# A change to a kernel

A Trainium2 kernel in Tile for eight cores. Each change is traced through the code before it is run; then its result is given, and at the end why.

## The inputs

From the reference program:

~~~python
kernel_name = 'mk_flamingo_gated_d1_seqx_r8_ee8ec2'
~~~

The reference program's inputs, by name, type and shape, before any split over the cores:

~~~text
x: bfloat16 [32, 128, 128]
ctx_1024: bfloat16 [32, 128, 128]
g_xattn: bfloat16 [1]
g_ffn: bfloat16 [1]
L0_xattn_Wqkv: bfloat16 [128, 384]
L0_xattn_bqkv: bfloat16 [384]
L0_xattn_Wqkv_aux: bfloat16 [128, 384]
L0_xattn_bqkv_aux: bfloat16 [384]
L0_xattn_Wo: bfloat16 [128, 128]
L0_xattn_bo: bfloat16 [128]
L0_xattn_g: bfloat16 [16]
L0_ffn_gate_w: bfloat16 [64, 128]
L0_ffn_gate_bias: bfloat16 [64]
L0_ffn_We_gate: bfloat16 [64, 128, 64]
L0_ffn_We_up: bfloat16 [64, 128, 64]
L0_ffn_We_down: bfloat16 [64, 64, 128]
L0_ffn_Ws_gate: bfloat16 [128, 64]
L0_ffn_Ws_up: bfloat16 [128, 64]
L0_ffn_Ws_down: bfloat16 [64, 128]
~~~

## The kernel

This version passes the check below.

~~~python
from contextlib import ExitStack, nullcontext
import concourse.bass as bass
import concourse.tile as tile
from concourse import mybir
from concourse.kernels.custom_comms.operand import get_peer_info
from concourse.libnrt import ArmIdentity
ACT = mybir.ActivationFunctionType
ALU = mybir.AluOpType
AX = mybir.AxisListType
ENG = mybir.EngineType
F32 = mybir.dt.float32
BF = mybir.dt.bfloat16
I32 = mybir.dt.int32
NB = 4
H = 16
DH = 8
D = 128
E = 64
NP = 32
NH = 2
HB = NB // NH
SCALE = 1.0 / (DH ** 0.5)
def input_shard_spec():
    c = ("core_a", "core_b", "hbm")
    return {"x": (c, None, None), "ctx_1024": (c, None, None)}
def _root_of(arm, n):
    want = arm.logical - arm.logical % 8
    base = int(arm) - int(arm) % 8
    for k in range(base, base + 8):
        a = ArmIdentity(k, n=n)
        if a.logical == want:
            return a
    raise AssertionError
def kernel(tc: tile.TileContext, ins: dict, outs: list) -> None:
    nc = tc.nc
    out = outs[0]
    ctx = ExitStack()
    with ctx:
        ctx.enter_context(nc.allow_low_precision(reason="bf16 operands"))
        cst = ctx.enter_context(tc.sbuf_pool(name="cst", bufs=1))
        wrk = ctx.enter_context(tc.sbuf_pool(name="wrk", bufs=2))
        moe = ctx.enter_context(tc.sbuf_pool(name="moe", bufs=6))
        hmp = ctx.enter_context(tc.sbuf_pool(name="hmp", bufs=14))
        dram = ctx.enter_context(tc.tile_pool(name="dram", bufs=1, space=bass.MemoryType.DRAM))
        pm = ctx.enter_context(tc.psum_pool(name="pm", bufs=2))
        cur = {}
        def open_pool(kind):
            if "cm" in cur:
                cur.pop("cm").__exit__(None, None, None)
            if kind:
                cur["n"] = cur.get("n", 0) + 1
                cur["cm"] = tc.psum_pool(name=f"pbig{cur['n']}", bufs=3 if kind == "att" else 6, reuse_waits="tile")
                cur["pool"] = cur["cm"].__enter__()
        open_pool("att")
        def big():
            return cur["pool"].tile([128, 2, 512], F32, name="big", tag="big")
        def bank():
            return cur["pool"].tile([128, 512], F32, name="bank", tag="bank")
        def misc(shape, dt=F32):
            return pm.tile(shape, dt, name="misc", tag="m")
        x_sb = cst.tile([128, NH, 2, D], BF, name="x_sb")
        c_sb = cst.tile([128, NH, 2, D], BF, name="c_sb")
        wq = cst.tile([128, 384], BF, name="wq")
        wa = cst.tile([128, 384], BF, name="wa")
        bcol = cst.tile([128, 2, 2], BF, name="bcol")
        bv = cst.tile([128, 2, D], BF, name="bv")
        bo = cst.tile([128, D], BF, name="bo")
        wo = cst.tile([128, D], BF, name="wo")
        gw = cst.tile([64, D], BF, name="gw")
        gb = cst.tile([128, E], BF, name="gb")
        gh = cst.tile([128, H], BF, name="gh")
        gx = cst.tile([128, 2], BF, name="gx")
        wg = cst.tile([128, E + 2, 64], BF, name="wg")
        wu = cst.tile([128, E + 2, 64], BF, name="wu")
        wd = cst.tile([128, NP + 1, D], BF, name="wd")
        def tok(ap):
            return ap.rearrange("b t d -> (b t) d").rearrange("(h p i) d -> p h (i d)", h=NH, i=2)
        def flat(t, h):
            return t[:, h].rearrange("p i d -> p (i d)")
        xin, cin = tok(ins["x"][:, :, :]), tok(ins["ctx_1024"][:, :, :])
        nc.sync.dma_start(out=flat(x_sb, 0), in_=xin[:, 0])
        nc.scalar.dma_start(out=c_sb[:].rearrange("p h i d -> p h (i d)"), in_=cin)
        nc.sync.dma_start(out=wq[:], in_=ins["L0_xattn_Wqkv"][:, :])
        nc.scalar.dma_start(out=wa[:], in_=ins["L0_xattn_Wqkv_aux"][:, :])
        for s, n in enumerate(("L0_xattn_bqkv", "L0_xattn_bqkv_aux")):
            nc.sync.dma_start(out=bcol[:, s, :], in_=ins[n][0:256].rearrange("(c p) -> p c", p=128))
        nc.sync.dma_start(out=gh[:], in_=ins["L0_xattn_g"][None, :].to_broadcast([128, H]))
        nc.sync.dma_start(out=flat(x_sb, 1), in_=xin[:, 1])
        nc.sync.dma_start(out=gx[:, 0:1], in_=ins["g_xattn"][None, :].to_broadcast([128, 1]))
        nc.sync.dma_start(out=gx[:, 1:2], in_=ins["g_ffn"][None, :].to_broadcast([128, 1]))
        for s, n in enumerate(("L0_xattn_bqkv", "L0_xattn_bqkv_aux")):
            nc.sync.dma_start(out=bv[:, s, :], in_=ins[n][256:384][None, :].to_broadcast([128, D]))
        nc.sync.dma_start(out=gw[:], in_=ins["L0_ffn_gate_w"][:, :])
        nc.sync.dma_start(out=bo[:], in_=ins["L0_xattn_bo"][None, :].to_broadcast([128, D]))
        nc.sync.dma_start(out=wo[:], in_=ins["L0_xattn_Wo"][:, :])
        nc.sync.dma_start(out=gb[:], in_=ins["L0_ffn_gate_bias"][None, :].to_broadcast([128, E]))
        nc.sync.dma_start(out=wg[:, E, :], in_=ins["L0_ffn_Ws_gate"][:, :])
        nc.sync.dma_start(out=wu[:, E, :], in_=ins["L0_ffn_Ws_up"][:, :])
        nc.sync.dma_start(out=wd[0:64, NP, :], in_=ins["L0_ffn_Ws_down"][:, :])
        for q in range(4):
            es = slice(q * 16, (q + 1) * 16)
            ps = slice(q * 8, (q + 1) * 8)
            nc.sync.dma_start(out=wg[:, es, :], in_=ins["L0_ffn_We_gate"][es, :, :].rearrange("e h f -> h e f"))
            nc.sync.dma_start(out=wu[:, es, :], in_=ins["L0_ffn_We_up"][es, :, :].rearrange("e h f -> h e f"))
            nc.sync.dma_start(out=wd[:, ps, :],
                              in_=ins["L0_ffn_We_down"][es, :, :].rearrange("(p two) f h -> (two f) p h", two=2))
        identb = cst.tile([128, 128], BF, name="identb")
        identf = cst.tile([128, 128], F32, name="identf")
        nc.vector.memset(identb[:], 0.0)
        mhalf = cst.tile([128, 2], F32, name="mhalf")
        nc.vector.memset(mhalf[:], -0.5)
        nc.gpsimd.affine_select(out=identb[:], in_=identb[:], compare_op=ALU.not_equal, fill=1.0, base=0,
                                pattern=[[-1, 128]], channel_multiplier=1)
        pidx = cst.tile([128, 1], I32, name="pidx")
        nc.gpsimd.iota(pidx[:], pattern=[[0, 1]], base=0, channel_multiplier=1)
        nc.gpsimd.memset(wg[:, E + 1, :], 0.0)
        nc.gpsimd.memset(wu[:, E + 1, :], 0.0)
        nc.gpsimd.memset(wd[64:128, NP, :], 0.0)
        jidx = cst.tile([128, 1], I32, name="jidx")
        jf = cst.tile([128, 1], F32, name="jf")
        jm = cst.tile([128, 4], BF, name="jm")
        warm = cst.tile([128, 1], F32, name="warm")
        nc.scalar.activation(warm[:], mhalf[:, 0:1], ACT.Exp)
        xnT = cst.tile([128, NB, 128], BF, name="xnT")
        cT = cst.tile([128, NB, 128], BF, name="cT")
        qbd = cst.tile([128, NB, 4, 128], BF, name="qbd")
        kT = cst.tile([128, 2, NB, 128], BF, name="kT")
        vau = cst.tile([128, 2, NB, H, DH + 1], BF, name="vau")
        xb = cst.tile([128, NH, 2, D], F32, name="xb")
        x1 = cst.tile([128, NH, 2, D], F32, name="x1")
        xhT = cst.tile([128, NH, 2, 128], BF, name="xhT")
        cwb = cst.tile([128, NH, NP, 256], BF, name="cwb")
        fin = cst.tile([128, NH, 2, D], BF, name="fin")
        every = cst.tile([128, 8, NH, 256], BF, name="every")
        for s in range(2):
            nc.vector.memset(vau[:, s, :, :, DH], 1.0)
        bcf = cst.tile([128, 2, 2], F32, name="bcf")
        gt = cst.tile([128, H], F32, name="gt")
        gate = cst.tile([128, 2, H], F32, name="gate")
        tg = cst.tile([128, 2], F32, name="tg")
        def ln_stats(src):
            st = wrk.tile([128, 2, 6], F32, name="st", tag="st")
            mv = wrk.tile([128, 2, 2], F32, name="mv", tag="mv")
            ve = wrk.tile([128, 2], F32, name="ve", tag="ve")
            rs = wrk.tile([128, 2], F32, name="rs", tag="rs")
            for i in range(2):
                nc.vector.bn_stats(st[:, i, :], src[:, i, :])
            for i in range(2):
                nc.vector.bn_aggr(mv[:, i, :], st[:, i, :])
            nc.vector.tensor_scalar(ve[:], mv[:, :, 1], 1e-5, None, op0=ALU.add)
            nc.gpsimd.tensor_tensor(rs[:], ve[:], mhalf[:], op=ALU.pow)
            return mv, rs
        def ln_apply(src, dst, mv, rs):
            for i in range(2):
                nc.vector.tensor_scalar(dst[:, i, :], src[:, i, :], mv[:, i, 0:1], rs[:, i:i + 1],
                                        op0=ALU.subtract, op1=ALU.mult)
        def t2(ap):
            return ap.rearrange("p (b t) -> p b t", b=HB)
        def evac_t(engine, dst, pt, h):
            o = dst[:, 2 * h:2 * h + 2, :].rearrange("d b (i p) -> d i b p", i=2)
            engine(o, pt[:].rearrange("d i (b p) -> d i b p", b=2))
        def transpose2(src, ident, dt):
            pt = misc([128, 2, 128], dt)
            for i in range(2):
                nc.tensor.transpose(pt[:, i, :], src[:, i, :], ident[:])
            return pt
        def project(src, w, h, with_q):
            bs = slice(2 * h, 2 * h + 2)
            ps = big()
            if with_q:
                nc.tensor.matmul(ps[:, 0, 0:256], lhsT=w[:, 0:128], rhs=src[:, bs, :], start=True, stop=True)
            nc.tensor.matmul(ps[:, 0, 256:512], lhsT=w[:, 128:256], rhs=src[:, bs, :], start=True, stop=True)
            for b in range(HB):
                nc.tensor.matmul(ps[:, 1, b * 128:(b + 1) * 128], lhsT=src[:, 2 * h + b, :], rhs=w[:, 256:384],
                                 start=True, stop=True)
            return ps
        def evac_v(k, h, ps):
            nc.vector.tensor_tensor(vau[:, k, 2 * h:2 * h + 2, :, 0:DH],
                                    ps[:, 1, 0:256].rearrange("p (b h d) -> p b h d", b=HB, h=H),
                                    gate[:, k, :].unsqueeze(1).unsqueeze(3).to_broadcast([128, HB, H, DH]), op=ALU.mult)
        def evac_k(k, h, ps, act):
            o, i = kT[:, k, 2 * h:2 * h + 2, :], t2(ps[:, 0, 256:512])
            if act:
                nc.scalar.activation(o, i, ACT.Identity, bias=bcf[:, k, 1:2])
            else:
                nc.vector.tensor_scalar(o, i, bcf[:, k, 1:2], None, op0=ALU.add)
        def evac_q(ps):
            qT = wrk.tile([128, 2, 128], BF, name="qT", tag="qT")
            nc.vector.tensor_scalar(qT[:], t2(ps[:, 0, 0:256]), bcf[:, 0, 0:1], None, op0=ALU.add)
            return qT
        def mask_q(b, qT):
            nc.vector.tensor_tensor(qbd[:, b], qT[:, b % 2].unsqueeze(1).to_broadcast([128, 4, 128]),
                                    jm[:].unsqueeze(2).to_broadcast([128, 4, 128]), op=ALU.mult)
        def project_second(mv, rs):
            xn = wrk.tile([128, 2, D], BF, name="xn", tag="xn")
            ln_apply(x_sb[:, 1], xn, mv, rs)
            yield from hold(3)
            pt = transpose2(xn, identb, BF)
            evac_t(nc.vector.tensor_copy, xnT, pt, 1)
            yield from hold(1)
            ps = project(xnT, wq, 1, True)
            qT = evac_q(ps)
            evac_k(0, 1, ps, False)
            evac_v(0, 1, ps)
            mask_q(2, qT)
            yield
            mask_q(3, qT)
        rcp = cst.tile([128, NB, 2 * H], F32, name="rcp")
        atT = {}
        units = [(b, k, c) for b in range(NB) for k in (1, 0) for c in range(2)]
        sps, es, ts, ots = {}, {}, {}, {}
        last_e = {}
        def scores(n):
            if n >= len(units):
                return
            b, k, c = units[n]
            sps[n] = big()
            for m in range(2):
                r = slice(32 * (2 * c + m), 32 * (2 * c + m) + 32)
                nc.tensor.matmul(sps[n][:, m, :], lhsT=kT[r, k, b, :], rhs=qbd[r, b, :, :], start=True, stop=True)
        def exps(n):
            last_e[0] = es[n] = moe.tile([128, 8, 128], BF, name="e", tag="e")
            nc.scalar.activation(es[n][:], sps.pop(n)[:].rearrange("p a n -> p (a n)"), ACT.Exp)
        def values(n):
            b, k, c = units[n]
            if b not in ots:
                ots[b] = misc([128, 2, H, DH + 1])
            o = ots[b]
            e = es.pop(n)
            for m in range(8):
                hd = 8 * c + m
                nc.tensor.matmul(o[:, k, hd, :], lhsT=e[:, m, :], rhs=vau[:, k, b, hd, :], start=True, stop=True)
            if n % 4 == 3:
                normalize(b, o)
        def normalize(b, o):
            ts[b] = wrk.tile([128, 2, H * DH], F32, name="t", tag="t")
            of = o[:].rearrange("p s h e -> p (s h) e")
            with tc.high_priority():
                nc.vector.reciprocal(rcp[:, b, :], of[:, :, DH])
                nc.vector.tensor_tensor(ts[b][:].rearrange("p s (h d) -> p (s h) d", d=DH), of[:, :, 0:DH],
                                        rcp[:, b, :].unsqueeze(2).to_broadcast([128, 2 * H, DH]), op=ALU.mult)
        def urgent(h):
            return nullcontext() if h == 0 else tc.high_priority(offset=250)
        def combine(b):
            h, k2 = divmod(b, HB)
            if k2 == 0:
                atT[h] = wrk.tile([128, 2, 128], BF, name="atT", tag="atT")
            t = ts.pop(b)
            at = wrk.tile([128, D], BF, name="at", tag="at")
            with urgent(h):
                nc.vector.tensor_tensor(at[:], t[:, 0], t[:, 1], op=ALU.add)
            yield from hold(2)
            pt = misc([128, 128], BF)
            with urgent(h):
                nc.tensor.transpose(pt[:], at[:], identb[:])
                nc.vector.tensor_copy(atT[h][:, :, k2 * 64:(k2 + 1) * 64], pt[:].rearrange("c (i p) -> c i p", i=2))
            yield from hold(1)
            if k2 == HB - 1:
                outproj(h)
                yield
                yield from route(h)
        flag = cst.tile([1, 1], I32, name="flag")
        def check_range():
            n = NB * 2 * H
            r = rcp[:].rearrange("p b h -> p (b h)")
            lo = wrk.tile([128, n], F32, name="lo", tag="lo")
            nc.vector.tensor_scalar(lo[:], r, 1e20, None, op0=ALU.is_le)
            ok = wrk.tile([128, n], F32, name="ok", tag="ok")
            cnt = wrk.tile([128, 1], F32, name="cnt", tag="cnt")
            nc.vector.scalar_tensor_tensor(ok[:], r, 1e-30, lo[:], op0=ALU.is_ge, op1=ALU.mult, accum_out=cnt[:])
            cb = wrk.tile([128, 2], BF, name="cb", tag="cb")
            nc.vector.tensor_copy(cb[:, 0:1], cnt[:])
            nc.vector.memset(cb[:, 1:2], 1.0)
            pt = misc([1, 1])
            nc.tensor.matmul(pt[:], lhsT=cb[:, 0:1], rhs=cb[:, 1:2], start=True, stop=True)
            nc.vector.tensor_copy(flag[:], pt[:])
        def safe_attention(b):
            o = misc([128, 2, H, DH + 1])
            for k in range(2):
                for i in range(4):
                    r = slice(32 * i, 32 * i + 32)
                    st = big()
                    for j in range(4):
                        nc.tensor.matmul(st[:, 0, j * 128:(j + 1) * 128], lhsT=qbd[r, b, j, :], rhs=kT[r, k, b, :],
                                         start=True, stop=True)
                    sv = st[:, 0, :].rearrange("p (j k) -> p j k", j=4)
                    mx = wrk.tile([128, 4], F32, name="mx", tag="mx")
                    nc.vector.tensor_reduce(mx[:], sv, op=ALU.max, axis=AX.X)
                    sh = wrk.tile([128, 4, 128], F32, name="sh", tag="sh")
                    nc.vector.tensor_tensor(sh[:], sv, mx[:].unsqueeze(2).to_broadcast([128, 4, 128]), op=ALU.subtract)
                    e = wrk.tile([128, 4, 128], BF, name="eq", tag="eq")
                    nc.scalar.activation(e[:], sh[:], ACT.Exp)
                    pt = misc([128, 4, 128], BF)
                    for j in range(4):
                        nc.tensor.transpose(pt[:, j, :], e[:, j, :], identb[:])
                    et = wrk.tile([128, 4, 128], BF, name="et", tag="et")
                    nc.vector.tensor_copy(et[:], pt[:])
                    for j in range(4):
                        nc.tensor.matmul(o[:, k, 4 * i + j, :], lhsT=et[:, j, :], rhs=vau[:, k, b, 4 * i + j, :],
                                         start=True, stop=True)
            normalize(b, o)
        def hold(k):
            for _ in range(k):
                yield
        def outproj(h):
            pw = misc([128, 2, D])
            with urgent(h):
                for i in range(2):
                    nc.tensor.matmul(pw[:, i, :], lhsT=atT[h][:, i, :], rhs=wo[:], start=True, stop=True)
                nc.vector.scalar_tensor_tensor(x1[:, h], pw[:], tg[:, 0:1], xb[:, h], op0=ALU.mult, op1=ALU.add)
        act_open = [False, False]
        nd = [0]
        routed = [False, False]
        def route(h):
            xf = wrk.tile([128, HB, D], F32, name="xf", tag="xf")
            with urgent(h):
                mv, rs = ln_stats(x1[:, h])
            yield
            with urgent(h):
                ln_apply(x1[:, h], xf, mv, rs)
            yield from hold(4)
            pt = misc([128, HB, 128])
            xl = wrk.tile([128, HB, 128], BF, name="xl", tag="xl")
            with urgent(h):
                for i in range(HB):
                    nc.tensor.transpose(pt[:, i, :], xf[:, i, :], identf[:])
                nc.vector.tensor_copy(xhT[:, h], pt[:])
                nc.vector.tensor_tensor(xl[:], pt[:], xhT[:, h], op=ALU.subtract)
            yield from hold(2)
            pl = misc([128, HB, E])
            with urgent(h):
                for i in range(HB):
                    nc.tensor.matmul(pl[:, i, :], lhsT=xhT[:, h, i, :], rhs=gwT[:], start=True, stop=False)
                    nc.tensor.matmul(pl[:, i, :], lhsT=xl[:, i, :], rhs=gwT[:], start=False, stop=True)
            sg = wrk.tile([128, HB, E], F32, name="sg", tag="sg")
            while not act_open[h]:
                yield
            th = wrk.tile([128, HB, E], F32, name="th", tag="th")
            nc.scalar.activation(th[:], pl[:], ACT.Tanh, scale=0.5)
            yield
            sc = wrk.tile([128, HB, E], F32, name="sc", tag="sc")
            gs = wrk.tile([128, HB, 8], F32, name="gs", tag="gs")
            g8 = wrk.tile([128, HB, 8, 8], F32, name="g8", tag="g8")
            t8 = wrk.tile([128, HB, 8], F32, name="t8", tag="t8")
            gm = wrk.tile([128, HB, 8], F32, name="gm", tag="gm")
            mk = wrk.tile([128, HB, E], F32, name="mk", tag="mk")
            m8 = wrk.tile([128, HB, 8], F32, name="m8", tag="m8")
            w = wrk.tile([128, HB, E], F32, name="w", tag="w")
            den = wrk.tile([128, HB], F32, name="den", tag="den")
            rd = wrk.tile([128, HB], F32, name="rd", tag="rd")
            wb = wrk.tile([128, HB, E], BF, name="wb", tag="wb")
            nc.gpsimd.tensor_scalar(sg[:], th[:], 0.5, 0.5, op0=ALU.mult, op1=ALU.add)
            two = range(HB)
            with (tc.high_priority() if h == 0 else urgent(h)):
                for i in two:
                    nc.vector.scalar_tensor_tensor(sc[:, i], th[:, i], 0.5, gbf[:], op0=ALU.mult, op1=ALU.add)
                for i in two:
                    for g in range(8):
                        nc.vector.max(g8[:, i, g, :], sc[:, i, g * 8:(g + 1) * 8])
                for i in two:
                    nc.vector.tensor_tensor(gs[:, i], g8[:, i, :, 0], g8[:, i, :, 1], op=ALU.add)
                for i in two:
                    nc.vector.max(t8[:, i], gs[:, i])
                for i in two:
                    nc.vector.tensor_tensor(gm[:, i], gs[:, i], t8[:, i, 3:4].to_broadcast([128, 8]), op=ALU.is_ge)
                for i in two:
                    nc.vector.tensor_scalar(gm[:, i], gm[:, i], 1e30, -1e30, op0=ALU.mult, op1=ALU.add)
                for i in two:
                    nc.vector.tensor_tensor(mk[:, i].rearrange("p (g e) -> p g e", g=8), sc[:, i].rearrange("p (g e) -> p g e", g=8),
                                            gm[:, i].unsqueeze(2).to_broadcast([128, 8, 8]), op=ALU.add)
                for i in two:
                    nc.vector.max(m8[:, i], mk[:, i])
                for i in two:
                    nc.vector.scalar_tensor_tensor(w[:, i], mk[:, i], m8[:, i, 7:8], sg[:, i],
                                                   op0=ALU.is_ge, op1=ALU.mult, accum_out=den[:, i:i + 1])
                for i in two:
                    nc.vector.tensor_scalar(rd[:, i:i + 1], den[:, i:i + 1], 1e-20, 0.4, op0=ALU.add, op1=ALU.mult)
                for i in two:
                    nc.vector.reciprocal(rd[:, i:i + 1], rd[:, i:i + 1])
                for i in two:
                    nc.vector.tensor_scalar(wb[:, i], w[:, i], rd[:, i:i + 1], None, op0=ALU.mult)
            yield from hold(5)
            pt = misc([64, HB, 128], BF)
            wT = wrk.tile([64, HB * 128], BF, name="wT", tag="wT")
            with urgent(h):
                for i in range(HB):
                    nc.tensor.transpose(pt[:, i, :], wb[:, i, :], identb[:])
                nc.vector.tensor_copy(wT[:], pt[:].rearrange("e b t -> e (b t)"))
            nd[0] += 1
            wdr = dram.tile([E, HB * 128], BF, name=f"wdr{nd[0]}")
            nc.sync.dma_start(out=wdr[:], in_=wT[:])
            for lo, hi in ((0, 2), (2, 8), (8, 18), (18, 32)):
                for two in range(2):
                    src = wdr[:].rearrange("(p two) t -> two p t", two=2)[two, lo:hi, :]
                    nc.sync.dma_start(out=cwb[two * 64:two * 64 + 64, h, lo:hi, :],
                                      in_=src.unsqueeze(0).to_broadcast([64, hi - lo, HB * 128]))
            routed[h] = True
        NG = NP // 2 + 1
        glist = [(h, g) for h in range(NH) for g in range(NG)]
        gus, ss, us, hms = {}, {}, {}, {}
        ybox = []
        def pairs_of(g):
            return (NP,) if g == 0 else (2 * g - 2, 2 * g - 1)
        def gate_up(n):
            if n >= len(glist):
                return
            h, g = glist[n]
            gus[n] = (bank(), bank())
            for t, w in ((0, wg), (1, wu)):
                for k, p in enumerate(pairs_of(g)):
                    nc.tensor.matmul(gus[n][t][:, k * 256:(k + 1) * 256],
                                     lhsT=w[:, 2 * p:2 * p + 2, :].rearrange("h e f -> h (e f)"),
                                     rhs=xhT[:, h], start=True, stop=True)
        def silu_mul(n, copy, pool=False):
            h, g = glist[n]
            w = 256 * len(pairs_of(g))
            gu = gus.pop(n)
            s = moe.tile([128, 512], BF, name="s", tag="s")
            nc.scalar.activation(s[:, 0:w], gu[0][:, 0:w], ACT.Silu)
            uin = gu[1][:, 0:w]
            if copy:
                uc = moe.tile([128, 512], BF, name="uc", tag="uc")
                nc.scalar.copy(uc[:, 0:w], uin)
                uin = uc[:, 0:w]
            us[n] = hmp.tile([128, 512], BF, name="u", tag="u")
            (nc.gpsimd if pool else nc.vector).tensor_tensor(us[n][:, 0:w], uin, s[:, 0:w], op=ALU.mult)
        def weigh(n, pool):
            h, g = glist[n]
            if g == 0:
                hms[n] = us.pop(n)
                return
            hms[n] = hmp.tile([128, 512], BF, name="hm", tag="hm")
            p = pairs_of(g)[0]
            eng = nc.gpsimd if pool else nc.vector
            eng.tensor_tensor(hms[n][:], us.pop(n)[:], cwb[:, h, p:p + 2, :].rearrange("p k t -> p (k t)"), op=ALU.mult)
        def down(n):
            h, g = glist[n]
            if not ybox:
                ybox.append(misc([128, NH, 2, D]))
            y = ybox[0]
            hm = hms.pop(n)
            prs = pairs_of(g)
            for k, p in enumerate(prs):
                for i in range(2):
                    nc.tensor.matmul(y[:, h, i, :], lhsT=hm[:, k * 256 + i * 128:k * 256 + (i + 1) * 128], rhs=wd[:, p, :],
                                     start=n == 0 and k == 0 and i == 0, stop=g == NG - 1 and k == 1, skip_group_check=True)
            if g == NG - 1:
                nc.vector.scalar_tensor_tensor(fin[:, h], y[:, h], tg[:, 1:2], x1[:, h], op0=ALU.mult, op1=ALU.add)
        gwT = cst.tile([128, E], BF, name="gwT")
        gbf = cst.tile([128, E], F32, name="gbf")
        def prepare():
            nc.gpsimd.tensor_copy(identf[:], identb[:])
            nc.gpsimd.tensor_scalar(gbf[:], gb[:], 0.5, None, op0=ALU.add)
            ptg = misc([128, E], BF)
            nc.tensor.transpose(ptg[:], gw[:], identb[0:64, 0:64])
            nc.vector.tensor_copy(gwT[:], ptg[:])
            bg = cst.tile([128, 2, D], F32, name="bg")
            for s in range(2):
                nc.gpsimd.tensor_tensor(bg[:, s, :].rearrange("p (h d) -> p h d", d=DH),
                                        bv[:, s, :].rearrange("p (h d) -> p h d", d=DH),
                                        gate[:, s, :].unsqueeze(2).to_broadcast([128, H, DH]), op=ALU.mult)
            yield
            bs = cst.tile([128, D], BF, name="bs")
            nc.gpsimd.tensor_tensor(bs[:], bg[:, 0], bg[:, 1], op=ALU.add)
            yield
            yield
            pt = misc([128, 128], BF)
            nc.tensor.transpose(pt[:], bs[:], identb[:])
            bT = cst.tile([128, 128], BF, name="bT")
            nc.vector.tensor_copy(bT[:], pt[:])
            yield
            pc = misc([128, D])
            nc.tensor.matmul(pc[:], lhsT=bT[:], rhs=wo[:], start=True, stop=True)
            crow = cst.tile([128, D], F32, name="crow")
            nc.vector.tensor_tensor(crow[:], pc[:], bo[:], op=ALU.add)
            nc.vector.tensor_scalar(crow[:], crow[:], tg[:, 0:1], None, op0=ALU.mult)
            for h in range(NH):
                nc.gpsimd.tensor_tensor(xb[:, h], x_sb[:, h], crow[:].unsqueeze(1).to_broadcast([128, 2, D]), op=ALU.add)
        n_arm = 128
        with tc.collective(replica_groups=[list(range(8))], shared_outs=[every[:]], sems=NH) as cc:
            def ship():
                ovs = [out[:, :, :].rearrange("(r b) t d -> r (b t) d", r=8)[:, h * 256:(h + 1) * 256, :]
                       .rearrange("r (p i) d -> p r (i d)", i=2) for h in range(NH)]
                for arm in tc.SwitchCoreId([ENG.Pool, ENG.SP], n=n_arm):
                    root = _root_of(arm, n_arm)
                    rank = arm.logical % 8
                    if rank:
                        pi = get_peer_info(arm.pa, root.pa)
                        for h in range(NH):
                            cc.remote_dma(every[:, rank, h, :], flat(fin, h), remote_sem=cc.sems[h],
                                          pid=pi.peer_pid, routing_id=pi.peer_routing_id, dma_engine_mask=pi.peer_dma_mask)
                    else:
                        total = 0
                        for k in range(int(arm) - int(arm) % 8, int(arm) - int(arm) % 8 + 8):
                            a = ArmIdentity(k, n=n_arm)
                            if k != int(arm):
                                total += bin(get_peer_info(a.pa, root.pa).peer_dma_mask).count("1")
                        cc.wait_entry_barrier(synchronizes=[every[:]])
                        for h in range(NH):
                            nc.sync.dma_start(out=ovs[h][:, 0], in_=flat(fin, h))
                            cc.wait_inc(cc.sems[h], total, acquire=[every[:, :, h, :]])
                            nc.sync.dma_start(out=ovs[h][:, 1:8], in_=every[:, 1:8, h, :])
            jobs = []
            def step():
                for j in list(jobs):
                    try:
                        next(j)
                    except StopIteration:
                        jobs.remove(j)
            with tc.manual_schedule(engines={ENG.Activation, ENG.DVE, ENG.Pool, ENG.PE}):
                l0 = ln_stats(x_sb[:, 0])
                nc.vector.tensor_scalar(jidx[:], pidx[:], 3, 3, op0=ALU.logical_shift_right, op1=ALU.bitwise_and)
                nc.vector.tensor_copy(jf[:], jidx[:])
                for j in range(4):
                    nc.vector.tensor_scalar(jm[:, j:j + 1], jf[:], float(j), SCALE, op0=ALU.is_equal, op1=ALU.mult)
                evac_t(nc.scalar.copy, cT, transpose2(c_sb[:, 0], identb, BF), 0)
                pc0 = project(cT, wa, 0, False)
                evac_t(nc.scalar.copy, cT, transpose2(c_sb[:, 1], identb, BF), 1)
                xn0 = wrk.tile([128, 2, D], BF, name="xn", tag="xn")
                ln_apply(x_sb[:, 0], xn0, *l0)
                nc.vector.tensor_copy(bcf[:], bcol[:])
                nc.scalar.activation(gt[:], gh[:], ACT.Tanh, scale=0.5)
                evac_k(1, 0, pc0, True)
                evac_t(nc.vector.tensor_copy, xnT, transpose2(xn0, identb, BF), 0)
                px = project(xnT, wq, 0, True)
                pc1 = project(cT, wa, 1, False)
                evac_k(1, 1, pc1, True)
                for k in range(2):
                    nc.vector.tensor_scalar(gate[:, k, :], gt[:], k - 0.5, 0.5, op0=ALU.mult, op1=ALU.add)
                evac_v(1, 0, pc0)
                qT0 = evac_q(px)
                evac_k(0, 0, px, True)
                nc.scalar.activation(tg[:], gx[:], ACT.Tanh)
                mask_q(0, qT0)
                scores(0)
                evac_v(0, 0, px)
                l1 = ln_stats(x_sb[:, 1])
                evac_v(1, 1, pc1)
                mask_q(1, qT0)
                scores(1)
            with tc.manual_schedule(engines={ENG.Activation}):
                jobs.append(project_second(*l1))
                for n in range(len(units)):
                    scores(n + 2)
                    exps(n)
                    step()
                    if n >= 1:
                        values(n - 1)
                    if n >= 4 and n % 4 == 0:
                        jobs.append(combine(n // 4 - 1))
                    if n == 3:
                        jobs.append(prepare())
                    step()
                values(len(units) - 1)
            open_pool("moe")
            with tc.manual_schedule(engines={ENG.Activation}):
                nc.scalar.activation(warm[:], last_e[0][:, 0, 0:1], ACT.Silu)
                act_open[0] = True
                jobs.append(combine(NB - 1))
                while not routed[0]:
                    step()
                gate_up(0)
                gate_up(1)
                CL, DL = 5, 7
                on_pool = (2, 4, 6, 8, 10, 12, 14, 16, 19, 21, 23, 25, 27, 29)
                mul_on_pool = (1, 2, 3, 5, 6, 7, 9)
                NT = len(glist)
                for n in range(NT + DL):
                    gate_up(n + 2)
                    if n == 20:
                        check_range()
                    if n == 8:
                        act_open[1] = True
                    if n < NT:
                        silu_mul(n, n in mul_on_pool or (n % 2 == 1 and n < NT - 2), n in mul_on_pool)
                    step()
                    if 0 <= n - CL < NT:
                        m = n - CL
                        weigh(m, m in on_pool)
                    if 0 <= n - DL < NT:
                        down(n - DL)
                    step()
                open_pool(None)
            nok = nc.values_load(flag[0:1, 0:1], engines=[ENG.PE, ENG.Activation, ENG.DVE, ENG.Pool, ENG.SP],
                                 min_val=0, max_val=NB * 2 * H * 128)
            with tc.If(nok < NB * 2 * H * 128, preferred_fallthrough_block=False):
                open_pool("att")
                for b in range(NB):
                    safe_attention(b)
                    for _ in combine(b):
                        pass
                open_pool("moe")
                ybox.clear()
                for n in range(len(glist)):
                    gate_up(n)
                    silu_mul(n, False)
                    weigh(n, False)
                    down(n)
                open_pool(None)
            ship()
~~~

## The check

Each version is built for the chip and then run in the instruction-level simulator with its race detector on. The run must end, and the outputs must be finite and agree with the reference within bounds. A version can fail by a data race, a semaphore race, a deadlock, NaN or inf, wrong values, a read of memory that it has not written, or a refusal by the build. The simulator fills memory that was never written with NaN and refuses most reads of bytes that still belong to an earlier tile. Tile gives a tile its slot at its first write; tiles of one tag take their slots in the order in which the code first writes them, while other ready work may be reordered; a deadlock over slots is found when the kernel is built. The race detector takes semaphore waits and drains, with what follows from them, as order. Queue order serves between TensorE's matmuls and transposes, except in the row-tile case below; on another engine it does not order a compute instruction's write after an earlier compute instruction's read, whatever the distance. It also counts as data races, when nothing orders them, two engines on one PSUM bank and 32-partition quadrant, reads included; two matmuls from different row tiles of one tiling mode into one bank and quadrant; and two Pool instructions in which different Q7 cores both read or both write the same 16 partitions, the cores being counted from each operand's start partition. A wait on an engine's compute instruction covers its earlier compute instructions. Most reads of SBUF or PSUM bytes last written under another tensor's name are refused, padding included.

## Change 1, to the kernel above

~~~diff
--- before.py
+++ after.py
@@ -42,7 +42,7 @@
         moe = ctx.enter_context(tc.sbuf_pool(name="moe", bufs=6))
         hmp = ctx.enter_context(tc.sbuf_pool(name="hmp", bufs=14))
         dram = ctx.enter_context(tc.tile_pool(name="dram", bufs=1, space=bass.MemoryType.DRAM))
-        pm = ctx.enter_context(tc.psum_pool(name="pm", bufs=2))
+        pm = ctx.enter_context(tc.psum_pool(name="pm", bufs=1))
         cur = {}
         def open_pool(kind):
             if "cm" in cur:
@@ -56,8 +56,8 @@
             return cur["pool"].tile([128, 2, 512], F32, name="big", tag="big")
         def bank():
             return cur["pool"].tile([128, 512], F32, name="bank", tag="bank")
-        def misc(shape, dt=F32):
-            return pm.tile(shape, dt, name="misc", tag="m")
+        def misc(shape, dt=F32, tag="m"):
+            return pm.tile(shape, dt, name="misc", tag=tag)
         x_sb = cst.tile([128, NH, 2, D], BF, name="x_sb")
         c_sb = cst.tile([128, NH, 2, D], BF, name="c_sb")
         wq = cst.tile([128, 384], BF, name="wq")
@@ -159,8 +159,8 @@
         def evac_t(engine, dst, pt, h):
             o = dst[:, 2 * h:2 * h + 2, :].rearrange("d b (i p) -> d i b p", i=2)
             engine(o, pt[:].rearrange("d i (b p) -> d i b p", b=2))
-        def transpose2(src, ident, dt):
-            pt = misc([128, 2, 128], dt)
+        def transpose2(src, ident, dt, tag="m"):
+            pt = misc([128, 2, 128], dt, tag)
             for i in range(2):
                 nc.tensor.transpose(pt[:, i, :], src[:, i, :], ident[:])
             return pt
@@ -224,7 +224,7 @@
         def values(n):
             b, k, c = units[n]
             if b not in ots:
-                ots[b] = misc([128, 2, H, DH + 1])
+                ots[b] = misc([128, 2, H, DH + 1], tag="o")
             o = ots[b]
             e = es.pop(n)
             for m in range(8):
@@ -275,7 +275,7 @@
             nc.tensor.matmul(pt[:], lhsT=cb[:, 0:1], rhs=cb[:, 1:2], start=True, stop=True)
             nc.vector.tensor_copy(flag[:], pt[:])
         def safe_attention(b):
-            o = misc([128, 2, H, DH + 1])
+            o = misc([128, 2, H, DH + 1], tag="o")
             for k in range(2):
                 for i in range(4):
                     r = slice(32 * i, 32 * i + 32)
@@ -436,7 +436,7 @@
         def down(n):
             h, g = glist[n]
             if not ybox:
-                ybox.append(misc([128, NH, 2, D]))
+                ybox.append(misc([128, NH, 2, D], tag="o"))
             y = ybox[0]
             hm = hms.pop(n)
             prs = pairs_of(g)
@@ -515,7 +515,7 @@
                     nc.vector.tensor_scalar(jm[:, j:j + 1], jf[:], float(j), SCALE, op0=ALU.is_equal, op1=ALU.mult)
                 evac_t(nc.scalar.copy, cT, transpose2(c_sb[:, 0], identb, BF), 0)
                 pc0 = project(cT, wa, 0, False)
-                evac_t(nc.scalar.copy, cT, transpose2(c_sb[:, 1], identb, BF), 1)
+                evac_t(nc.scalar.copy, cT, transpose2(c_sb[:, 1], identb, BF, "o"), 1)
                 xn0 = wrk.tile([128, 2, D], BF, name="xn", tag="xn")
                 ln_apply(x_sb[:, 0], xn0, *l0)
                 nc.vector.tensor_copy(bcf[:], bcol[:])
@@ -548,7 +548,7 @@
                         values(n - 1)
                     if n >= 4 and n % 4 == 0:
                         jobs.append(combine(n // 4 - 1))
-                    if n == 3:
+                    if n == 1:
                         jobs.append(prepare())
                     step()
                 values(len(units) - 1)
~~~

### Trace

1. The diff, hunk by hunk.
 - `pm` goes from `bufs=2` to `bufs=1`.
 - `misc` takes `tag="m"`, and `transpose2` passes a tag on.
 - `values`, `safe_attention` and `down` (the `ybox` tile) use tag "o".
 - The second context transpose uses "o".
 - `prepare()` joins `jobs` at `n == 1` instead of 3.
 - No semaphore, shape or index changes.

2. PSUM space. Before: one tag with two slots is 2 banks, plus "att" with 3 × `big` (2·512·4 = 4096 B, 2 banks each) = 6, total 8. Now two tags with one slot each is again 2 banks. "moe" has 6 one-bank slots, also 8 in total. The largest "o" tile is `[128, NH, 2, D]` F32, 2·2·128·4 = 2048 B, exactly one bank. The attention tile is 2·16·9·4 = 1152 B. The largest "m" tiles are 1024 B. Everything fits.

3. Call forms. `misc([128, 2, 128], dt, tag)` matches `misc(shape, dt=F32, tag="m")`, and `tag="o"` leaves F32. `transpose2(c_sb[:, 1], identb, BF, "o")` still yields a bf16 tile for a bf16 transpose, with unit-step, even runs. Operands and engines stay as they were.

4. Prologue, where PE, DVE, Activation and Pool are all in manual order. The m tiles are c0, then xn0; the o tile is c1. xn0's transposes need c0's `nc.scalar.copy`. That copy comes before `evac_t(nc.scalar.copy, cT, ..., 1)` on Activation and needs only the c0 transposes. No later PE work feeds it. The three `big` tiles pc0, px, pc1 are as before: `scores(0)` needs pc0 released, whose last reader `evac_v(1, 0, pc0)` stands before `mask_q(0, qT0)` on DVE. Closed.

5. Is any "m" tile still unread when the code first writes the next? With one slot, that could close a cycle if its reader depends on the later tile. Within one resumption of a generator, these are written and fully read: `project_second`'s pt, all three of `prepare` (ptg, pt, pc), `combine`'s pt, `outproj`'s pw, `route`'s first pt (`xhT` copy and `xl` subtract) and `route`'s last pt (`wT` copy). The exception is `pl`: its matmuls come before `while not act_open[h]: yield`, and its reader `nc.scalar.activation(th[:], pl[:], ...)` after.

6. `pl` for h = 0, counted by steps (s1 and s2 of each trip). combine(1) is appended at n = 8.
 - 8s2: `at`, first yield; 9s1: second yield.
 - 9s2: pt and copy; 10s1: outproj(0).
 - 10s2: `ln_stats`; 11s1: `ln_apply`, then four yields at 11s1, 11s2, 12s1, 12s2.
 - 13s1: pt transposes; 13s2: the second of the two yields.
 - 14s1: `pl` is written.

 combine(2) is appended at n = 12: 12s2 `at`, 13s1 yield, 13s2 pt and copy, 14s1 finished, since k2 = 0. Its "m" tile therefore comes at 13s2, one step before `pl`.

7. What else asks for "m" between 14s1 and th(0)? `project_second` and `prepare` are over (step 9). combine(3) is appended after the loop. `act_open[0] = True` is set before the first `step()`, and the combine(1) job stands ahead of combine(3) in `jobs`, so that step emits th(0) first. combine(3) writes pt on its third step. No "m" tile lies between.

 Could th(0) itself wait on something held? Activation order puts exps(15) and the warm Silu before it. Those need scores, `e` slots and `values`, and `values` needs the "o" slot. None of them needs an "m" tile later than `pl`.

8. `pl` for h = 1. Let combine(3)'s first step be 1. pt is at 3, outproj at 4, `ln_stats` at 5, `ln_apply` at 6, transposes at 10, `pl` at 12. route(0): th at 1, the selection at 2, five yields at 2 to 6, last pt at 7, where `routed[0]` turns true and the while loop ends. Steps 8 and 9 are trip n = 0, so step 12 is n = 2, s1. `act_open[1]` is set at n = 8, and th(1) is emitted in that trip's first step. The "m" users nearby: route(0)'s pt at step 7 is earlier, and `check_range` comes at n = 20. `down(0)` at n = 7 uses "o". route(1)'s last pt is at 11s1, before n = 20. Closed.

 th(1) follows silu 0 to 8, all with h = 0, whose PSUM banks come from the pool that `open_pool("moe")` opens. No loop.

9. `prepare` at n = 1. Its first resumption is 1s2 (ptg, bg), then 2s1 (bs), 2s2, 3s1 (pt, bT), 3s2 (pc, crow, xb). Is every source written earlier in the code? `identb`, `gb`, `gw`, `bv`, `bo`, `wo`, `x_sb` come from the setup lines. `gate` and `tg` are written in the prologue. Yes. At 1s2 `project_second` runs first: its pt is written and copied, then ptg follows. At 2s1 it uses only `big`. The consumer of `xb` is outproj(0) at 10s1, and of `gwT` and `gbf` route at 14s1 and later, all after their writes. `project_second` still sets qbd[2] and qbd[3] before scores(8).

10. The "o" sequence: c1, ots[0] to ots[3], y.
 - First trip: values(0) at n = 1 needs c1's copy, done in the prologue.
 - Middle: values(4) at n = 5 needs `normalize(0)`, emitted with values(3) at n = 4. `normalize` needs a `t` slot out of 2. ts[2] needs ts[0] released by combine(0)'s add, ts[3] needs combine(1)'s add at 8s2. Both adds need only their own t tiles and an `at` slot. `at` for b = 2 needs `at` 0 released by a transpose long before `pl`.
 - Last: ots[3] is normalised after values(15), then y is written from `down(0)`. y lives until fin(1) with no other "o" request.

11. Accumulation bits of y. The Trainium skill's PSUM page says a `first_mm` matmul clears the bits of the whole bank for the quadrants written, and later matmuls overwrite where a bit is clear. `start=n == 0 and k == 0 and i == 0` is one such matmul, and y alone owns the "o" bank meanwhile, so no foreign `start` clears partial sums. The attention groups each start and stop in one matmul, never accumulating, so mutual clearing is harmless.

12. Bank conflicts. "m" and "o" lie in different banks. A reused slot is guarded by the release, which depends on every accessor of the old tile. Two live tiles never share a bank, so ACT reading `pl` and PE writing y cannot meet.

13. Fallback branch. y's readers precede `safe_attention(0)`. Each trip there writes o ("o") and, per i, pt ("m"), copied at once; `normalize` then frees o. `combine(b)` runs to exhaustion with both `act_open` true, so `pl` is read before any other "m". `ybox.clear()` gives a fresh "o" tile, after the last o was normalised. Closed.

14. Weighing. Bank totals are unchanged at 8. The riskiest new access is the next first write to "m" while `pl` waits for its Tanh. It closes with th(0) ahead of combine(3)'s pt, and for h = 1 by `down` having moved to "o". The lost second slot costs overlap only. The forecast is a pass, with a small remainder for scheduler behaviour over the single slots.

Verdict before the run: it passes the check (chance of passing: 90 in 100).

### Result

The version passed the check.

## Why change 1 passed

A near version deadlocked:

~~~text
concourse.bass_interp.DeadlockException: Deadlock detected!
Tile misc_1397 (needed by I-1398, InstMatmult from kernel.py::295) is waiting for a slot of tag 'm' of pool 'pm' (bufs=1); all of that tag's slots are held by misc_1363.
Tile eq_1439 (needed by I-1440, InstActivation from kernel.py::292) is waiting for a slot of tag 'eq' (without tag= or offset=, a tile's tag is its name) of pool 'wrk' (bufs=2); all of that tag's slots are held by eq_1395, eq_1417.
Tile sh_1481 (needed by I-1482, InstTensorTensor from kernel.py::290) is waiting for a slot of tag 'sh' (without tag= or offset=, a tile's tag is its name) of pool 'wrk' (bufs=2); all of that tag's slots are held by sh_1437, sh_1459.
[cut]
~~~

From that version to this one:

~~~diff
--- before.py
+++ after.py
@@ -276,5 +276,5 @@
             nc.vector.tensor_copy(flag[:], pt[:])
         def safe_attention(b):
-            o = misc([128, 2, H, DH + 1])
+            o = misc([128, 2, H, DH + 1], tag="o")
             for k in range(2):
                 for i in range(4):
~~~

The rule comes from the code and the near version's message: a tag with one slot admits a new tile only after the old tile's last accessor, here its last reader. No skill page is needed.

The tightest place is `safe_attention`. Its `o` is first written by the value matmuls of k = 0, i = 0, after that trip's `pt` has been copied by `nc.vector.tensor_copy(et[:], pt[:])`. It then stays live over all 2·4 = 8 trips until `normalize(b, o)`. Each of the other seven trips writes a fresh `pt` of tag "m". The line `o = misc([128, 2, H, DH + 1], tag="o")` puts the two in different slots.

The near version left `o` on "m". There `misc_1397`, likely the `pt` of i = 1, waits for the slot held by `misc_1363`, likely `o`. Releasing `o` needs `normalize`, which needs that `pt`. The `eq` and `sh` waits are followers. The branch is scheduled whether or not it is taken, so the build stops. In the passing kernel before the change, `bufs=2` gave `o` and `pt` a slot each.

On the main path `pl` alone outlives its step on "m". Until its Tanh no other "m" tile is first written, because `act_open[0]` is set before the first `step()` while combine(3) writes pt only on its third step, and `down` takes its tile from "o".

On a chip. No chip run of this version is shown, and a pass in the simulator leaves that open.

The trace in hindsight. The forecast was right. Step 13 covers the place that the near version breaks: "writes o ("o") and, per i, pt ("m"), copied at once; `normalize` then frees o". It closes the place without saying that a shared tag would deadlock, and step 14 ranks the `pl` window as the greater risk. Steps 6 to 8 recount correctly: `pl` at 14s1, then step 12, which is trip n = 2, and th(1) at n = 8. The counts of steps 2, 9 and 10 also hold. The run settles the remaining doubt about the scheduler over single slots. No step rested on left-out lines.

To carry over. When a PSUM tag is cut to one slot and split by lifetime, list every tile that stays live while another of its tag is first written, in the fallback branch as well, since the build schedules that branch too.
